# A change to a kernel

A Trainium2 kernel in raw Bass. Each change is traced through the code before it is run; then its result is given, and at the end why.

## The inputs

From the reference program:

~~~python
kernel_name = 'mk_cond_seq_d4_seqx_r4_98c09a'
~~~

The reference program's inputs, by name, type and shape:

~~~text
x: float32 [2, 1024, 256]
cond_1024: float32 [2, 256]
L0_cond_attention_weights: float32 [256, 16]
L0_cond_temperature: float32 [1, 1, 16]
L0_cond_values: float32 [256, 16, 64]
L0_cond_operator: float32 [1024, 256]
L0_cond_ff1: float32 [512, 256]
L0_cond_ff1_bias: float32 [1, 1, 256]
L0_cond_ff2: float32 [256, 256]
L0_cond_ff2_bias: float32 [1, 1, 256]
L0_cond_ln_gamma: float32 [256]
L0_cond_ln_beta: float32 [256]
L1_cond_norm1_w: float32 [256]
L1_cond_film1_w: float32 [256, 512]
L1_cond_film1_b: float32 [512]
L1_cond_q_w: float32 [256, 256]
L1_cond_q_b: float32 [256]
L1_cond_k_w: float32 [256, 256]
L1_cond_k_b: float32 [256]
L1_cond_v_w: float32 [256, 256]
L1_cond_v_b: float32 [256]
L1_cond_proj_w: float32 [256, 256]
L1_cond_proj_b: float32 [256]
L1_cond_norm2_w: float32 [256]
L1_cond_film2_w: float32 [256, 512]
L1_cond_film2_b: float32 [512]
L1_cond_mlp_w1: float32 [256, 1024]
L1_cond_mlp_b1: float32 [1024]
L1_cond_mlp_w2: float32 [1024, 256]
L1_cond_mlp_b2: float32 [256]
L2_cond_ln_g: float32 [256]
L2_cond_ln_b: float32 [256]
L2_cond_Wg: float32 [256, 256]
L2_cond_bg: float32 [256]
L2_cond_Wb: float32 [256, 256]
L2_cond_bb: float32 [256]
L2_cond_Wqkv: float32 [768, 256]
L2_cond_bqkv: float32 [768]
L2_cond_Wp: float32 [256, 256]
L2_cond_bp: float32 [256]
L2_cond_W1: float32 [1024, 256]
L2_cond_b1: float32 [1024]
L2_cond_W2: float32 [256, 1024]
L2_cond_b2: float32 [256]
L3_cond_W_ada: float32 [256, 256]
L3_cond_b_ada: float32 [256]
L3_cond_ln1_g: float32 [256]
L3_cond_ln1_b: float32 [256]
L3_cond_Wqkv: float32 [3072, 256]
L3_cond_qn_g: float32 [64]
L3_cond_qn_b: float32 [64]
L3_cond_kn_g: float32 [64]
L3_cond_kn_b: float32 [64]
L3_cond_Wout: float32 [256, 1024]
L3_cond_mlp_g: float32 [256]
L3_cond_mlp_b: float32 [256]
L3_cond_Wgate: float32 [8, 256]
L3_cond_fc1s: float32 [8, 1024, 256]
L3_cond_b1s: float32 [8, 1024]
L3_cond_fc2s: float32 [8, 256, 1024]
L3_cond_b2s: float32 [8, 256]
~~~

## The kernel

This version passes the check below. Parts that the changes do not touch are left out, as marked.

~~~python
from contextlib import ExitStack
import concourse.bass as bass
from concourse import mybir
F32 = mybir.dt.float32
BF16 = mybir.dt.bfloat16
F32R = mybir.dt.float32r
U32 = mybir.dt.uint32
ALU = mybir.AluOpType
ACT = mybir.ActivationFunctionType
AX = mybir.AxisListType
P = 128
B, S, D = 2, 1024, 256
# ... lines 13 to 15 left out
C = 512
# ... lines 17 to 230 left out
        self.sums = 0
# ... lines 232 to 266 left out
def layer0(nc, sems, g, w, w1, w2, w3):
    EPS_ATT, EPS_LN = 1e-30, 1e-6
    FT = H * 64 // P
    with Stage(nc, sems, "l0") as s:
# ... lines 271 to 301 left out
        bank = [s.ps(f"bank{i}") for i in range(8)]
# ... lines 303 to 449 left out
        def _(pe):
# ... lines 451 to 489 left out
            for c in range(NC):
# ... lines 491 to 495 left out
                for j in range(1, FT):
# ... lines 497 to 500 left out
                    if j == 3:
                        if c == 0:
                            film.pe_sums(pe)
                        elif c == 1:
                            later.pe_cols(pe)
                        elif c == 2:
# ... lines 507 to 513 left out
                elif c == 1:
                    later.wait_cols_read(pe)
                elif c == 2:
# ... lines 517 to 535 left out
        def _(dve):
# ... lines 537 to 583 left out
            for c in range(NC):
                for j in range(FT):
# ... lines 586 to 592 left out
                    if j == 3:
# ... lines 594 to 596 left out
                        elif c == 1:
                            later.dve_cols(dve)
                        elif c == 2:
# ... lines 600 to 723 left out
        bank = [s.ps(f"bank{i}") for i in range(8)]
# ... lines 725 to 821 left out
def layer1_attention(nc, sems, g, w):
    with Stage(nc, sems, "l1att") as s:
# ... lines 824 to 829 left out
        score = [s.ps(f"score{i}", (P, S)) for i in range(2)]
# ... lines 831 to 848 left out
        def _(pe):
# ... lines 850 to 884 left out
            for t in range(T + 1):
                if t < T:
# ... lines 887 to 889 left out
                    for c in range(S // C):
                        for kf in range(KF):
                            for i, (x, y) in enumerate(PASSES):
                                mm = pe.matmul(score[t % 2][:, c * C:(c + 1) * C], qp[x][:, kf, t * P:(t + 1) * P],
# ... lines 894 to 902 left out
        def _(dve):
# ... lines 904 to 921 left out
            for t in range(T + 1):
                if t < T:
                    dve.wait_ge(scores, t + 1)
                    dve.tensor_reduce(nmax[:, t:t + 1], score[t % 2][:, :], AX.X, ALU.max, negate=True).then_inc(maxes, 1)
# ... lines 926 to 934 left out
        def _(act):
# ... lines 936 to 943 left out
            for t in range(T + 1):
                if t >= 1:
                    high(t - 1)
                if t < T:
# ... lines 948 to 950 left out
                    act.activation(prob[:, t % 2, :], score[t % 2][:, :], ACT.Exp, bias=nmax[:, t:t + 1],
# ... lines 952 to 971 left out
        bank = [s.ps(f"bank{i}") for i in range(8)]
# ... lines 973 to 1100 left out
class Heads:
# ... lines 1102 to 1104 left out
    def __init__(self, s, parts, V, out, ident, hd, vscale):
        self.V, self.out, self.ident, self.hd, self.vscale = V, out, ident, hd, vscale
        self.K = s.sb("K", [P, 2, 2, C], F32R)
        self.Q = s.sb("Q", [P, 2, 2, S], F32R)
# ... lines 1109 to 1113 left out
        self.score = [s.ps(f"score{i}", (P, S)) for i in range(2)]
# ... lines 1115 to 1128 left out
    def sp_program(self, sp):
        def load(n):
            u = n % 2
            self.need(sp, self.scores, TB * (n - 1))
            for p_ in range(2):
                for c in range(2):
                    r = slice(c * self.hd, (c + 1) * self.hd)
                    sp.dma_start(self.Q[r, u, p_, :].bitcast(F32), self.q[p_, n, :, :]).then_inc(self.loaded[u], 16)
                    sp.dma_start(self.K[r, u, p_, :].bitcast(F32), self.k[p_, n, :, c * C:(c + 1) * C]).then_inc(self.loaded[u], 16)
# ... lines 1138 to 1163 left out
    def pe_program(self, pe):
        def score(g):
# ... lines 1166 to 1170 left out
            for i, (x, y) in enumerate(PASSES):
                for c in range(2):
                    r = slice(c * self.hd, (c + 1) * self.hd)
                    mm = pe.matmul(self.score[t % 2][:, c * C:(c + 1) * C], self.Q[r, u, x, t * P:(t + 1) * P],
                                   self.K[r, u, y, :], start=i == 0, stop=i == 2)
# ... lines 1176 to 1198 left out
        for g in range(TB * self.N + self.LAG + TB):
            if g < TB * self.N:
                score(g)
# ... lines 1202 to 1212 left out
        at = t * P + half * P // 2
# ... lines 1214 to 1219 left out
    def dve_program(self, dve):
        for g in range(TB * self.N + self.LAG):
            if g < TB * self.N:
# ... lines 1223 to 1225 left out
                dve.tensor_reduce(self.nmax[:, t % 4:t % 4 + 1], self.score[t % 2][:, :], AX.X, ALU.max,
# ... lines 1227 to 1234 left out
    def act_program(self, act):
# ... lines 1236 to 1239 left out
        for g in range(TB * self.N + self.LAG + 2 * TB):
            if self.LAG <= g < TB * self.N + self.LAG:
                self.empty(act, g - self.LAG, 1)
            if g < TB * self.N:
# ... lines 1244 to 1247 left out
                act.activation(self.prob[:, q, :], self.score[g % 2][:, :], ACT.Exp, bias=self.nmax[:, q:q + 1],
# ... lines 1249 to 1260 left out
class NarrowPairs:
# ... lines 1262 to 1266 left out
    SPLIT = 48
    def __init__(self, s, parts, V, out, ident, hd, vscale):
        self.V, (self.out, self.sums), self.hd, self.vscale = V, out, hd, vscale
        self.mw = 32
        self.K, self.Q = s.sb("K", [P, self.SLOTS, S], F32R), s.sb("Q", [P, self.SLOTS, S], F32R)
# ... lines 1272 to 1278 left out
        self.score = [s.ps(f"score{i}") for i in range(3)]
        self.ob = s.ps("out")
        self.loaded = [s.sem(f"loaded{i}") for i in range(self.SLOTS)]
        self.stored = [s.sem(f"stored{i}") for i in range(2)]
        (self.ones, self.more_ones, self.constants, self.staged, self.rowsums, self.maxes, self.high, self.split, self.turned, self.shifted,
         self.scores, self.exps, self.mixed, self.ocopied) = (s.sem(n) for n in (
             "k_ones", "k_more_ones", "v_constants", "v_staged", "row_scores", "maxima", "maxima_hi", "maxima_lo", "maxima_turned",
             "shift_in_stack", "scores", "exps", "mixed", "out_copied"))
        self.q, self.k = parts
    def need(self, eng, sem, value):
        if value > 0:
            eng.wait_ge(sem, value)
    def there(self, m):
        return 0 <= m < self.N
    def ahead(self, m, k):
        return (m + 1, k + 4) if k < 4 else (m + 2, k - 4)
    TURNS = range(-2, B * H // 2 + 1)
    def sp_program(self, sp):
        hd = self.hd
        def load(m):
            u = m % self.SLOTS
            self.need(sp, self.scores, 4 * TB * (m - self.SLOTS + 1))
            if m == 0:
                sp.wait_ge(self.ones, 2)
            elif m < self.SLOTS:
                sp.wait_ge(self.more_ones, 2 * m)
            for h in range(2):
                n, r = 2 * m + h, 64 * h
                sp.dma_start(self.Q[r:r + 2 * hd, u, :].bitcast(F32),
                             self.q[n, :, :, :].rearrange("p d s -> (p d) s")).then_inc(self.loaded[u], 16)
                sp.dma_start(self.K[r + hd:r + 3 * hd, u, :].bitcast(F32),
                             self.k[n, :, :, :].rearrange("p d s -> (p d) s")).then_inc(self.loaded[u], 16)
                sp.dma_start(self.Q[r + 2 * hd:r + 3 * hd, u, :].bitcast(F32), self.q[n, 0, :, :]).then_inc(self.loaded[u], 16)
                sp.dma_start(self.K[r:r + hd, u, :].bitcast(F32), self.k[n, 0, :, :]).then_inc(self.loaded[u], 16)
        def store(m):
            o = m % 2
            sp.wait_ge(self.ocopied, m + 1)
            for h in range(2):
                for c in range(2):
                    r = self.mw * (2 * h + c)
                    sp.dma_start(self.out[2 * m + h, :, c * C:(c + 1) * C], self.osb[r:r + hd, o, :]).then_inc(self.stored[o], 16)
            sp.dma_start(self.sums[2 * m:2 * m + 2, :].rearrange("a (c w) -> (a c) w", w=C),
                         self.osb[hd:P:self.mw, o, :]).then_inc(self.stored[o], 16)
        def place_shift(m):
            u = m % self.SLOTS
            sp.wait_ge(self.turned, m + 1)
            for h in range(2):
                for q in range(4):
                    r, row = 32 * q + h * 2 * TB, 64 * h + self.SPLIT
                    sp.dma_start(self.Q[row:row + 2, u, :].bitcast(F32).rearrange("a (t q w) -> a t q w", t=TB, q=4)[:, :, q, :],
                                 self.shift[r:r + 2 * TB, :]).then_inc(self.shifted, 16)
        for m in range(2):
            load(m)
        self.side.sp_load(sp, 0)
        for m in self.TURNS:
            if m == 3:
                self.side.sp_load(sp, 1)
                self.side.sp_load_rest(sp)
            if m >= -1 and self.there(m + 3):
                load(m + 3)
            if self.there(m - 1):
                store(m - 1)
            if self.there(m + 1):
                place_shift(m + 1)
        self.side.sp_wait(sp)
        for u in range(2):
            sp.wait_ge(self.stored[u], 16 * self.STORES * self.N // 2)
    def pe_program(self, pe):
        def row(m, t, h, c):
            u, r = m % self.SLOTS, 64 * h
            if c == 0:
                if t == 0:
                    pe.wait_ge(self.loaded[u], (m // self.SLOTS + 1) * 16 * self.LOADS)
                self.need(pe, self.maxes, (TB * m + t) * 2 + h - 1)
            mm = pe.matmul(self.rowb[h][:, c * C:(c + 1) * C], self.Q[r:r + self.SPLIT, u, t * P:(t + 1) * P],
                           self.K[r:r + self.SPLIT, u, c * C:(c + 1) * C], start=True, stop=True)
            if c == 1:
                mm.then_inc(self.rowsums, 1)
        def again(t, h, c):
            u, r = (self.N - 1) % self.SLOTS, 64 * h
# ... lines 1359 to 1364 stand in the diff
            if k == 0 and h == 1 and c == 0:
                pe.wait_ge(self.shifted, 8 * 16 * (m + 1))
            self.need(pe, self.exps, v - 2)
            pe.matmul(self.score[v % 3][:, :], self.K[r:r + self.SPLIT + 2, u, k * P:(k + 1) * P],
                      self.Q[r:r + self.SPLIT + 2, u, c * C:(c + 1) * C], start=True, stop=True).then_inc(self.scores, 1)
        def mix(m, k, part):
            g = TB * m + k
            if part == 0:
                pe.wait_ge(self.exps, 4 * (g + 1))
            if k == 0 and part == 0:
                pe.wait_ge(self.staged, m + 1)
                self.need(pe, self.ocopied, m)
            at, w = (part * C // 2, C // 2) if 0 < k < TB - 1 else (0, C)
            for h in range(2):
                for c in range(2):
                    r = self.mw * (2 * h + c)
                    mm = pe.matmul(self.ob[r:r + self.mw, at:at + w], self.vs[:, m % self.SLOTS, h, k, :],
                                   self.pT[:, g % 4, h, c * C + at:c * C + at + w], start=k == 0, stop=k == TB - 1)
            if at + w == C:
                mm.then_inc(self.mixed, 1)
        for m in self.TURNS:
            for k in range(TB):
                mr, tr = self.ahead(m, k)
                for phase in range(2):
                    for c in range(2):
                        if self.there(mr):
                            row(mr, tr, phase, c)
                        elif mr >= self.N and self.there(m):
# ... lines 1393 to 1398 stand in the diff
    def dve_program(self, dve):
        for h in range(2):
            dve.memset(self.K[64 * h + 32:64 * h + 64, 0, :].bitcast(F32), 1.0).then_inc(self.ones, 1)
        for m in self.TURNS:
            for k in range(TB):
                mr, tr = self.ahead(m, k)
                if not self.there(mr):
                    continue
                for h in range(2):
                    at = h * TB + tr
                    dve.wait_ge(self.rowsums, (TB * mr + tr) * 2 + h + 1)
                    dve.tensor_reduce(self.nm[:, mr % 2, at:at + 1], self.rowb[h][:, :], AX.X, ALU.max,
                                      negate=True).then_inc(self.maxes, 1)
                if tr == TB - 1:
                    dve.wait_ge(self.maxes, 2 * TB * (mr + 1))
                    self.need(dve, self.turned, mr)
                    nm = self.nm[:, mr % 2, :].rearrange("p (h t) -> p h t", h=2)
                    parts = self.parts_nm[:, :].rearrange("p (h a t) -> p h a t", h=2, a=2)
                    dve.tensor_copy(parts[:, :, 0, :], nm).then_inc(self.high, 1)
                    dve.wait_ge(self.high, mr + 1)
                    dve.tensor_tensor(parts[:, :, 1, :], nm, parts[:, :, 0, :].bitcast(F32), ALU.subtract).then_inc(self.split, 1)
                    dve.wait_ge(self.split, mr + 1)
                    self.need(dve, self.shifted, 8 * 16 * mr)
                    dve.transpose(self.shift[:, :], self.parts_nm[:, :].bitcast(F32)).then_inc(self.turned, 1)
    def act_program(self, act):
        def ocopy(m):
            act.wait_ge(self.mixed, TB * (m + 1))
            self.need(act, self.stored[m % 2], 16 * self.STORES * (m // 2))
            act.activation(self.osb[:, m % 2, :], self.ob[:, :], ACT.Copy).then_inc(self.ocopied, 1)
        for m in self.TURNS:
            for k in range(TB):
                g = TB * m + k
                for h in (1, 0):
                    if h == 0 and k == self.LAG - 1 and self.there(m - 1):
                        ocopy(m - 1)
                    if not self.there(m):
                        continue
                    for c in range(2):
                        v = 4 * g + 2 * (1 - h) + c
                        act.wait_ge(self.scores, v + 1)
                        if h == 1 and c == 0:
                            self.need(act, self.mixed, g - 3)
                        act.activation(self.pT[:, g % 4, h, c * C:(c + 1) * C], self.score[v % 3][:, :],
                                       ACT.Exp).then_inc(self.exps, 1)
    def pool_program(self, pool):
        for u in range(1, self.SLOTS):
            for h in range(2):
                pool.memset(self.K[64 * h + 32:64 * h + 64, u, :].bitcast(F32), 1.0).then_inc(self.more_ones, 1)
                pool.wait_ge(self.more_ones, 2 * (u - 1) + h + 1)
        for u in range(self.SLOTS):
            pool.memset(self.vs[:, u, :, :, :], 1.0 / self.vscale).then_inc(self.constants, 1)
        for m in range(self.N):
            if m in (self.SLOTS, 2 * self.SLOTS):
                self.side.pool_centre(pool, m // self.SLOTS - 1)
            pool.wait_ge(self.constants, m % self.SLOTS + 1)
            self.need(pool, self.mixed, TB * (m - self.SLOTS + 1))
            for h in range(2):
                ins = pool.tensor_copy(self.vs[:, m % self.SLOTS, h, :, 0:self.hd], self.V[:, 2 * m + h, :, :])
            ins.then_inc(self.staged, 1)
def layer2_qkv(nc, sems, g, w):
    HD = D // H
    with Stage(nc, sems, "l2qkv") as s:
        X, V, wT = g["X"], g["V2"], g["w2qkvT"]
        wv_ = wT[:, :].rearrange("p (k m c) -> p k c m", k=KF, c=3)
        bc, br = g["bc2"], g["br2"]
        full = s.sb("full", [P, 2, 4, C])
        hi, lo = s.sb("hi", [P, 2, 4, C], F32R), s.sb("lo", [P, 2, 4, C], F32R)
        bank = [s.ps(f"bank{i}") for i in range(8)]
        nt = NormTurn(s, X, g["gain2"], g["shift2"], g["ident"], bank[0:2], 1e-5)
        sums, fulls, his, los, stored, vs, vc = (s.sem(n) for n in (
            "qk_sum", "qk_full", "qk_hi", "qk_lo", "stored", "v_sum", "v_copied"))
        block = s.block()
        @block.sync
        def _(sp):
            for c in range(NC):
                b, at = c * C // S, c * C % S
                for n in range(4):
                    qk, m = divmod(n, KF)
                    for part, (src, made) in enumerate(((hi, his), (lo, los))):
                        sp.wait_ge(made, c * 4 + n + 1)
# ... lines 1479 to 1575 left out
        h0, at = c * C // S * H + 2 * n * i, c * C % S
# ... lines 1577 to 1579 left out
        at = slice(i * C, (i + 1) * C)
# ... lines 1581 to 1590 left out
        bank = [s.ps(f"bank{i}") for i in range(4)]
        tb = [s.ps(f"turned{kf}") for kf in range(KF)]
        lgb = s.ps("logits")
        zeroed, padded, his, los, sums, added, turned, xcopied, lgs, kept, back = (s.sem(n) for n in (
            "gate_zeros", "gate_weights", "out_hi", "out_lo", "sums", "added", "x_turned", "x_copied", "logits_made", "logits_kept", "logits_turned"))
# ... lines 1596 to 1697 left out
        sm = s.sb("sums", [P, SB])
# ... lines 1699 to 1701 left out
        bank = [s.ps(f"bank{i}") for i in range(4)]
# ... lines 1703 to 1838 left out
        (sums, copied, squared, vs, vc, ch, inverse, root, normed, turned, fulls, his, los) = (s.sem(n) for n in (
            "qk_sum", "qk_copied", "squared", "v_sum", "v_copied", "chain", "inverse", "root", "normed", "turned",
            "full", "hi", "lo"))
# ... lines 1842 to 2016 left out
def layer3_experts(nc, sems, g, w, out, ew):
# ... lines 2018 to 2023 left out
    with Stage(nc, sems, "choose") as s:
        X, ident = g["X"], g["ident"]
        bank = [s.ps(f"bank{i}") for i in range(6)]
# ... lines 2027 to 2033 left out
        same, below, tmp = s.sb("same", [P, P]), s.sb("below", [P, P]), s.sb("tmp", [P, P])
# ... lines 2035 to 2278 left out
        def _(dve):
# ... lines 2280 to 2300 left out
            def norm(k):
                if k < T:
                    dve.bn_stats(st[:, k, :], X[:, k, :]).then_inc(ln, 1)
                elif k < T + T // 2:
# ... lines 2305 to 2307 left out
                elif k == T + T // 2:
                    dve.wait_ge(ln, 2 * T)
                    dve.tensor_scalar(rstd[:, :], mv[:, :, 1], 1e-5, None, ALU.add).then_inc(ln, 1)
                elif k == T + T // 2 + 1:
                    dve.wait_ge(ln, 2 * T + 1)
                    dve.reciprocal(rstd[:, :], rstd[:, :]).then_inc(inverse, 1)
                elif k == T + T // 2 + 4:
# ... lines 2315 to 2506 left out
~~~

## The check

Each version is built for the chip and then run in the instruction-level simulator with its race detector on. The run must end, and the outputs must be finite and agree with the reference within bounds. A version can fail by a data race, a semaphore race, a deadlock, NaN or inf, wrong values, a read of memory that it has not written, or a refusal by the build. The simulator fills memory that was never written with NaN and refuses most reads of bytes that still belong to an earlier tile.

## Change 1, to the kernel above

~~~diff
--- before.py
+++ after.py
@@ -1359,6 +1359,10 @@
             pe.wait_ge(self.maxes, 2 * TB * self.N)
             pe.matmul(self.rowb[h][:, c * C:(c + 1) * C], self.Q[r:r + self.SPLIT, u, t * P:(t + 1) * P],
                       self.K[r:r + self.SPLIT, u, c * C:(c + 1) * C], start=True, stop=True)
+        def ahead_of_scores(t, h, c):
+            r = 64 * h
+            pe.matmul(self.score[2 - 2 * h][:, :], self.Q[r:r + self.SPLIT, 0, t * P:(t + 1) * P],
+                      self.K[r:r + self.SPLIT, 0, c * C:(c + 1) * C], start=True, stop=True)
         def score(m, k, h, c):
             u, r = m % self.SLOTS, 64 * h
             v = 4 * (TB * m + k) + 2 * (1 - h) + c
@@ -1393,6 +1397,8 @@
                             again(tr, phase, c)
                         if self.there(m):
                             score(m, k, 1 - phase, c)
+                        elif m < 0 and self.there(mr):
+                            ahead_of_scores(tr, 1 - phase, c)
                     mine, kk = (m, k - self.LAG) if k >= self.LAG else (m - 1, k - self.LAG + TB)
                     if self.there(mine) and (phase == 0 or 0 < kk < TB - 1):
                         mix(mine, kk, phase)
~~~

### Trace

1. Hunk 1 adds `ahead_of_scores(t, h, c)`, a PE matmul. It writes all of bank `score[2 - 2 * h]`, reads 48 partitions of `Q` slot 0 and `K` slot 0 from 64h, and has no wait and no increment. Hunk 2 adds its call, `elif m < 0 and self.there(mr)`, with arguments `(tr, 1 - phase, c)`.

2. Trips. `ahead` gives m=-2: k=0..3 → mr=-1, absent; k=4..7 → mr=0, tr=0..3. m=-1: k=0..3 → mr=0, tr=4..7; k=4..7 → mr=1, tr=0..3. The call runs 12 × 2 phases × 2 c = 48 times. From m=0 on, `self.there(m)` holds until m=N, where m is not negative, so no further call occurs. Columns `t * P` end at 1024 at most, `c * C` likewise.

3. Shapes. Stationary is 48×128 F32R, moving is 48×512 F32R, output 128×512 fp32 = 2 KiB, one bank. `score` already fills the same tile from a 512-column operand. The operand dtypes and 48 partitions match `row`. Start partitions 0 and 64 agree between the two operands.

4. Is slot 0 written before the first read? The first PE work is `row(0, 0, 0, 0)` at m=-2, k=4, phase 0, c=0, which does `pe.wait_ge(self.loaded[u], (m // self.SLOTS + 1) * 16 * self.LOADS)`. The added call follows it on the same queue, with h=1: rows 64..111. `load(0)` issues 8 DMAs on `loaded[0]`, four per h, covering Q rows r..r+47 and K rows r..r+47. `LOADS` is set in an unprinted line, but `row(0,0,1,*)` reads those same h=1 rows behind the same `loaded` count, and the full count of 8 × 16 = 128 is what the loads make. Both halves are present.

5. Does anything write slot 0 during the calls? `place_shift(0)` waits `turned` ≥ 1, met after the 16 maxima of mr=0, so it can land during m=-1, k≥4, while slot 0 is still read. It writes `Q[row:row+2]` with row=64h+48: partitions 48, 49 and 112, 113. The reads stop at 47 and 111. No byte is shared. The ones in K rows 32..63 and 96..127 of slot 0 precede its load through `sp.wait_ge(self.ones, 2)`.

6. The reload of slot 0 is `load(SLOTS)`, which needs `scores` ≥ 4·TB. Those increments sit on matmuls issued after all 48 added ones. The Trainium skill states in its tensor engine page that MATMULs start and complete in program order, so the last of those scores implies that the added reads are over.

7. Do the writes disturb a reader? ACT reads `score[v % 3]` only after `scores` ≥ v+1. The first increment comes from `score(0, 0, 1, 0)`, after every added call. No added call increments `scores`, `rowsums` or `maxes`, so every count stands.

8. Two row tiles in one bank? K=48 at partition 0 and at 64 lie in different row groups. The Trainium skill's PSUM page says two TensorE writes from different row tiles of one tiling mode into one bank × quadrant collide when nothing orders them. Added h=1 goes to `score[0]`, h=0 to `score[2]`, so each bank sees one row position. The neighbouring `row` uses `rowb[phase]`, another bank pair, while the added call has h=1-phase.

9. The handover to real scores. v=0: h=1, bank 0, the row position that wrote it. v=1: h=1, bank 1, never touched by the added code. v=2: h=0, bank 2, with `self.need(pe, self.exps, 0)`, no wait; the earlier writer of bank 2 was also h=0. v=3: h=0 into bank 0, last written from h=1; `need` asks `exps` ≥ 1, which means that v=0 was completed and read. v=4: h=1, bank 1, `exps` ≥ 2. The mapping `2 - 2 * h` matches v=0 and v=2 exactly.

10. Accumulation state. Every added matmul is `start=True, stop=True`, and so is every score: the flag clears the bank's bits and overwrites. Nothing of the added product reaches an Exp.

11. Deadlock: the added matmuls hold no wait. They lengthen PE's queue between `row` calls, whose `maxes` waits depend only on earlier `rowsums`. DVE proceeds as before.

12. Weighing. The riskiest new access is the unwaited write of `score[2]` before v=2, closed by the same row position and PE program order. Next comes the read beside `place_shift(0)`, closed by partitions 47 against 48. The results are discarded, and the forecast is that the version passes.

Verdict before the run: it passes the check (chance of passing: 94 in 100).

### Result

The version passed the check. It also gave the right result on a Trainium2 chip.

## Why change 1 passed

A near version failed with a data race:

~~~text
PsumBankConflict: PSUM bank conflict (core 0): PE WRITE(l2h_score0) and the earlier PE WRITE(l2h_score0) both use PSUM bank 4, partitions 0-31, and nothing orders them: the earlier instruction is PE instruction #1936 and engine PE is only synchronized with PE instructions through #1932. PSUM collision: two Tensor Engine matmuls from different row tiles (stationary operands at SBUF partitions 64 and 0, tiling mode 64x128) write the same PSUM bank quadrant (partitions 0-127 and 0-127) without ordering. The PE array runs different row tiles of one tiling mode concurrently; on trn2 this is NRT error 1004 (PSUM_COLLISION) at 4 or more fp32 columns per matmul and silently wrong sums at 1-2 columns [cut]
~~~

From that version to this one:

~~~diff
--- before.py
+++ after.py
@@ -1362,5 +1362,5 @@
         def ahead_of_scores(t, h, c):
             r = 64 * h
-            pe.matmul(self.score[(2 * h + c) % 3][:, :], self.Q[r:r + self.SPLIT, 0, t * P:(t + 1) * P],
+            pe.matmul(self.score[2 - 2 * h][:, :], self.Q[r:r + self.SPLIT, 0, t * P:(t + 1) * P],
                       self.K[r:r + self.SPLIT, 0, c * C:(c + 1) * C], start=True, stop=True)
         def score(m, k, h, c):
~~~

Most easily broken was the bank chosen for the new matmuls, because they carry no wait and alternate between row tiles at partitions 64 and 0. The line `pe.matmul(self.score[2 - 2 * h][:, :]` sends h=1 (stationary from partition 64) always to `score[0]`, and h=0 (partition 0) always to `score[2]`. No bank gets both during the 48 calls.

The first real scores agree: v=0 is h=1 in `score[0]`, v=2 is h=0 in `score[2]`, and v=1 takes the untouched `score[1]`. At v=3 row position 0 enters `score[0]`, behind `self.need(pe, self.exps, v - 2)`, which asks `exps` ≥ 1, so v=0 has finished and been read.

The near version used `(2 * h + c) % 3`. There h=1, c=1 gives bank index 0, and so does h=0, c=0, the next added matmul. The message reports `l2h_score0` written from stationary partitions 64 and 0 with PE synchronized only through #1932 while the earlier write is #1936. That pair is likely these two calls; the message gives no h or c.

The rule is in the message and in the Trainium skill's PSUM page: row tiles of one tiling mode may not write one bank × quadrant unordered.

The trace in hindsight. The forecast was right. Steps 8 and 9 decided it: step 8 gives each bank one row position, and step 9 matches `2 - 2 * h` to v=0 and v=2 and finds the `exps` wait before v=3. Steps 4 and 8 rest partly on left-out lines: the values of `LOADS` and `hd`, and the allocation of `rowb`. The counts recompute: 12 pairs of m and k (4 at m=-2, 8 at m=-1) with 2 phases and 2 c give 48 calls, and 8 loads give 128. The pass settles the simulator's view of those doubts, and the right chip result is evidence of its own.

To carry over. When unwaited matmuls from alternating row tiles of one tiling mode are added, list for each PSUM bank × quadrant the stationary start partition of every writer in that mode in issue order, through the first real writes, and require a wait that covers the earlier write, or an explicit drain, wherever it changes.
